# A change to a kernel

A Trainium2 kernel in raw Bass. Each change is traced through the code before it is run; then its result is given, and at the end why.

## The inputs

From the reference program:

~~~python
kernel_name = 'mk_sandwich_d4_jaxref_r8_647c21'
~~~

The reference program's inputs, by name, type and shape:

~~~text
L0_attn_x: float32 [8, 256, 128]
L0_attn_W_qk: float32 [128, 128]
L0_attn_W_v: float32 [128, 128]
L0_attn_alibi_slope: float32 [1]
L0_ffn_Wr: float32 [8, 128]
L0_ffn_br: float32 [8]
L0_ffn_W1: float32 [8, 512, 128]
L0_ffn_b1: float32 [8, 512]
L0_ffn_W2: float32 [8, 128, 512]
L0_ffn_b2: float32 [8, 128]
L0_ffn_ln_w: float32 [128]
L0_ffn_ln_b: float32 [128]
L1_attn_W_qkv: float32 [384, 128]
L1_attn_W_proj: float32 [128, 128]
L1_attn_b_proj: float32 [128]
L1_attn_ln_gamma: float32 [128]
L1_attn_ln_beta: float32 [128]
L1_attn_spatial_centers: float32 [128, 2]
L1_ffn_router_w: float32 [8, 128]
L1_ffn_router_bias: float32 [8]
L1_ffn_sw1: float32 [128, 256]
L1_ffn_sw3: float32 [128, 256]
L1_ffn_sw2: float32 [256, 128]
L1_ffn_ew1: float32 [8, 128, 128]
L1_ffn_ew2: float32 [8, 128, 128]
L2_attn_Wq: float32 [128, 128]
L2_attn_bq: float32 [128]
L2_attn_Wk: float32 [128, 128]
L2_attn_bk: float32 [128]
L2_attn_Wv: float32 [128, 128]
L2_attn_bv: float32 [128]
L2_attn_Wo: float32 [128, 128]
L2_attn_bo: float32 [128]
L2_ffn_shared_up: float32 [1, 128, 512]
L2_ffn_shared_down: float32 [1, 512, 128]
L2_ffn_routed_up: float32 [8, 128, 512]
L2_ffn_routed_down: float32 [8, 512, 128]
L2_ffn_router_w: float32 [128, 8]
L3_attn_W_in: float32 [128, 512]
L3_attn_conv_w: float32 [256, 4]
L3_attn_conv_b: float32 [256]
L3_attn_W_x: float32 [256, 129]
L3_attn_A_log: float32 [256, 64]
L3_attn_dt_bias: float32 [256]
L3_attn_D: float32 [256]
L3_attn_W_out: float32 [256, 128]
L3_ffn_Wr: float32 [128, 8]
L3_ffn_br: float32 [8]
L3_ffn_W1: float32 [8, 128, 512]
L3_ffn_b1: float32 [8, 512]
L3_ffn_W2: float32 [8, 512, 128]
L3_ffn_b2: float32 [8, 128]
~~~

## The kernel

This version passes the check below. Parts that the changes do not touch are left out, as marked.

~~~python
from contextlib import ExitStack
import numpy as np
import concourse.bass as bass
from concourse import mybir
ALU = mybir.AluOpType
ACT = mybir.ActivationFunctionType
F32 = mybir.dt.float32
BF16 = mybir.dt.bfloat16
AX_X = mybir.AxisListType.X
P = 128
D = 128
SEQ = 256
NSEQ = 8
GT = 512
GROUPS = NSEQ * SEQ // GT
TILES = GT // P
PAIR = GT // SEQ
HEADS = 16
HD = D // HEADS
QUAD = 32
HG = HEADS // 4
PARTS = 3
BLOCK = PARTS * HD
PRODUCTS = PARTS * BLOCK
E = 8
N_STATE = 64
HALVES = 2
TAPS = 4
LN_EPS = 1e-5
# ... lines 30 to 36 stand in the diff
    def __call__(self, instruction):
# ... lines 38 to 45 stand in the diff
SPLIT = 2 * (PARTS - 1)
TOP2 = 11
STEPS = {
    "a0": HEAD + PAIR + 1 + TILES + TAIL,
    "f0": HEAD + 1 + TOP2 + 5 + 1 + NORM + 2 + TAIL,
    "a1": HEAD + SPLIT + NORM + 2 + SPLIT + TILES + 2 + TAIL,
# ... lines 52 to 58 stand in the diff
    ctx = ExitStack()
    with ctx:
        def sb(name, shape, dt=F32):
            return ctx.enter_context(nc.sbuf_tensor(name, shape, dt))
        def sem(name):
            return ctx.enter_context(nc.semaphore(name))
        bank = ctx.enter_context(nc.psum_tensor("bank", [P, 8, 512], F32))
        stream = sb("stream", [P, GROUPS * TILES, D])
        normed = sb("normed", [P, TILES, D])
        normed_t = sb("normed_t", [P, GT])
# ... lines 69 to 72 left out
        var_eps = sb("var_eps", [P, TILES])
        rstd = sb("rstd", [P, TILES])
        minus_half = sb("minus_half", [P, TILES])
        ident = sb("ident", [P, P])
# ... lines 77 to 81 left out
        hidden_room = sb("hidden_room", [P, 8 * GT])
# ... lines 83 to 85 left out
        room_s = sb("room_s", [P, 2 * GT])
# ... lines 87 to 111 left out
        loaded = {k: sem(f"loaded_{k}") for k in ("x", "const", "a0", "f0", "a1", "f1", "a2", "f2", "a3", "f3")}
# ... lines 113 to 118 stand in the diff
        xt_ready = sem("xt_ready")
        normed_t_ready = sem("normed_t_ready")
# ... lines 121 to 133 stand in the diff
            total, apart, inner, outer = (spread_[:, n, :] for n in range(4))
            dve.tensor_tensor(total, stats[:, :, 1], stats[:, :, 4], ALU.add)
            dve.tensor_tensor(apart, stats[:, :, 1], stats[:, :, 4], ALU.subtract)
            link(dve.tensor_tensor(inner, stats[:, :, 2], stats[:, :, 5], ALU.add))
# ... lines 138 to 173 stand in the diff
        a0_v = a0_room[:, GT:2 * GT].rearrange("p (t d) -> p t d", d=D)
        a0_s, a0_p, a0_pt = (a0_room[:, 2 * GT + n * 3 * PAIR * P:2 * GT + (n + 1) * 3 * PAIR * P]
                             .rearrange("p (b c) -> p b c", b=PAIR) for n in range(3))
        a0_bias = sb("a0_bias", [P, 3 * P])
        row_max = sb("row_max", [P, TILES])
# ... lines 179 to 185 stand in the diff
                m = pe.matmul(bank[:, 1, i * D:(i + 1) * D], normed_t[:, i * P:(i + 1) * P], w["a0_w"][:, D:2 * D],
                              start=True, stop=True)
            m.then_inc(a0["v_psum"], 1)
            pe.wait_ge(a0["q"], g + 1)
# ... lines 190 to 194 left out
            for b in range(PAIR):
# ... lines 196 to 198 left out
                m.then_inc(a0["pt_psum"], 1)
            pe.wait_ge(a0["v"], g + 1)
            for b in range(PAIR):
                pe.wait_ge(a0["pt"], g * PAIR + b + 1)
                o = bank[:, 6, b * 2 * D:(b + 1) * 2 * D]
                pe.matmul(o[:, 0:D], a0_pt[:, b, 0:P], a0_v[:, 2 * b, :], start=True, stop=True)
# ... lines 205 to 212 stand in the diff
                act.wait_ge(a0["s"], (g * PAIR + b) * 2 + 2)
                for n, (lo, hi) in enumerate(((0, P), (P, 3 * P))):
                    r = 2 * b + n
                    act.activation(a0_p[:, b, lo:hi], a0_s[:, b, lo:hi], ACT.Exp, bias=row_max[:, r:r + 1],
                                   accum_out=row_sum[:, r:r + 1]).then_inc(a0["p"], 1)
# ... lines 218 to 226 stand in the diff
                dve.wait_ge(a0["s_psum"], g * PAIR + b + 1)
                link(dve.tensor_tensor(a0_s[:, b, :], bank[:, 2 + b, 0:3 * P], a0_bias[:, :], ALU.add))
                for n, (lo, hi) in enumerate(((0, P), (P, 3 * P))):
# ... lines 230 to 235 stand in the diff
            for i in range(TILES):
# ... lines 237 to 239 left out
        mh_room = room_s[:, :].rearrange("p (c t) -> p c t", c=2)
        mh_parts = sb("mh_parts", [P, 2, PARTS, GT], BF16)
# ... lines 242 to 246 left out
        pos_done = sem("pos_done")
        max_f = sb("max_f", [PARTS * QUAD, GT])
        max_b = sb("max_b", [PARTS * QUAD, GT], BF16)
# ... lines 250 to 257 stand in the diff
        a1_bias3 = sb("a1_bias3", [P, 3, BW], BF16)
# ... lines 259 to 262 left out
        dy_sem = sem("dy_sem")
        MH_SEMS = ("q_psum", "q", "q_parts", "k_psum", "k", "k_round", "k_left", "v_psum", "v", "written", "stacked",
                   "s_psum", "max", "max3", "maxt_psum", "max_parts", "st_psum",
                   "p", "ot_psum", "ot", "otb_psum", "on", "ont_psum", "ont", "proj")
# ... lines 267 to 279 stand in the diff
            m.then_inc(s["v_psum"], 1)
            rows = slice(0, PRODUCTS + PARTS) if masked else slice(0, PRODUCTS)
            pe.wait_ge(s["stacked"], (m0 + 1) * 16 * 2 * PARTS)
            pe.wait_ge(s["v"], m0 + 1)
# ... lines 284 to 356 left out
            for n in range(PAIR * HG):
# ... lines 358 to 363 stand in the diff
                for hg in range(HG):
                    m = pe.transpose(bank[:, i, hg * P:(hg + 1) * P], mh_ot[:, b * HG + hg, qt * P:(qt + 1) * P], ident[:, :])
                m.then_inc(s["otb_psum"], 1)
            for i in range(TILES):
                pe.wait_ge(s["on"], m0 * TILES + i + 1)
                m = pe.transpose(bank[:, 4, i * P:(i + 1) * P], mh_on[:, i, :, :].rearrange("p h d -> p (h d)"), ident[:, :])
            m.then_inc(s["ont_psum"], 1)
            pe.wait_ge(s["ont"], m0 + 1)
            for i in range(TILES):
# ... lines 373 to 398 stand in the diff
                    act.wait_ge(s["ot_psum"], m0 * PAIR * HG + n - 1)
                for j in range(4):
                    act.wait_ge(s["st_psum"], (m0 * PAIR * HG + n) * 4 + j + 1)
# ... lines 402 to 431 stand in the diff
            for n in range(TILES * 2):
                i, half = divmod(n, 2)
                dve.wait_ge(s["s_psum"], m0 * TILES * 2 + n + 1)
                keys = P * (i % 2 + 1) if masked else SEQ
                first = bank[:, 4 * half:4 * half + 4, :].rearrange("p b (c k) -> p (b c) k", c=2)[:, :, 0:keys]
# ... lines 437 to 439 left out
            dve.tensor_copy(mh_max[:, :, 1:PARTS, 0:HEADS],
                            mh_max[:, :, 0:1, 0:HEADS].to_broadcast([P, TILES, PARTS - 1, HEADS])).then_inc(s["max3"], 1)
            dve.wait_ge(s["maxt_psum"], m0 + 1)
            left = bank[0:PARTS * QUAD, 0, :]
            for part in range(PARTS - 1):
                link(dve.tensor_copy(max_b[:, :], left))
                link(dve.scalar_tensor_tensor(max_f[:, :], max_b[:, :], w["part_masks"][0:PARTS * QUAD, part:part + 1], left,
# ... lines 447 to 452 stand in the diff
                link(dve.reciprocal(mh_rec[:, i, :], parts[:, :, HD]))
                dve.tensor_tensor(mh_on[:, i, :, :], parts[:, :, 0:HD], mh_rec[:, i, :, None].to_broadcast([P, HEADS, HD]),
                                  ALU.mult).then_inc(s["on"], 1)
            dve.wait_ge(s["proj"], m0 + 1)
# ... lines 457 to 460 left out
            else:
# ... lines 462 to 474 stand in the diff
                             mh_parts[:, c, 0:last - first, :]).then_inc(s["written"], 16)
            sp.wait_ge(s["q_parts"], m0 + 1)
            to_scr(q_scr, 0, PARTS, 0)
            sp.wait_ge(s["k_round"], (m0 + 1) * PARTS)
# ... lines 479 to 484 stand in the diff
                      .then_inc(s["stacked"], 16)
        hidden = hidden_room[:, :].rearrange("p (i f t) -> p i f t", i=2, f=4)
# ... lines 487 to 492 left out
        gates = sb("gates", [P, TILES, E])
        gates_t = sb("gates_t", [E, GT])
# ... lines 495 to 499 left out
        moe = {k: {s: sem(f"{k}_{s}") for s in MOE_SEMS if k in ONLY.get(s, (k,))} for k in ("f0", "f1", "f2", "f3")}
# ... lines 501 to 506 left out
        def moe_tensor(pe, k, g):
# ... lines 508 to 514 stand in the diff
                              start=True, stop=True)
            m.then_inc(s["logit_psum"], 1)
            def up_to(i):
                n_tiles, gate = ex[i]
                n_up = 2 * n_tiles if k == "f1" and gate is None else n_tiles
                for f in range(n_up):
                    u = up_tiles(k, i) + f
                    if u >= 4:
                        if k == "f1" and u < 6:
                            pe.wait_ge(s["silu"], g * 2 + u - 4 + 1)
                        elif k == "f1" and u < 8:
# ... lines 526 to 531 stand in the diff
                n_tiles, _ = ex[i]
                h0 = hid_tiles(k, i)
                if k == "f1" and i == 0:
# ... lines 535 to 542 stand in the diff
                                      down[:, (h0 + f) * D:(h0 + f + 1) * D], start=f == 0, stop=f == n_tiles - 1)
                m.then_inc(s["down_psum"], 1)
            up_to(0)
# ... lines 546 to 552 stand in the diff
                    m.then_inc(s["gt_psum"], 1)
                    pe.wait_ge(s["gt"], g + 1)
                    for t_ in range(TILES):
# ... lines 556 to 566 stand in the diff
            elif k == "f2":
# ... lines 568 to 572 left out
            for i, (n_tiles, gate) in enumerate(ex):
                if k == "f1" and gate is None:
                    for f in range(n_tiles):
# ... lines 576 to 583 stand in the diff
                    func = ACT.Relu if k == "f3" else ACT.Gelu
                    if k in ("f0", "f3"):
                        m = act.activation(hidden[:, i % 2, f, :], bank[:, u % 4, :], func, bias=w[f"{k}_b1"][:, u:u + 1])
# ... lines 587 to 597 stand in the diff
                return a[:, :, None].to_broadcast([P, TILES, E])
# ... lines 599 to 608 left out
            if k in ("f0", "f3"):
                link(dve.tensor_tensor(logits[:, :, :], logit_psum, w[f"{k}_br"][:, :, :], ALU.add))
                top_two(logits[:, :, :])
                dve.tensor_tensor(top[:, 4, :], top[:, 1, :], top[:, 0, :], ALU.subtract).then_inc(s["exp_in"], 1)
# ... lines 613 to 615 left out
                link(dve.tensor_tensor(top[:, 3, :], top[:, 5, :], top[:, 2, :], ALU.mult))
# ... lines 617 to 629 stand in the diff
                link(dve.tensor_scalar(work[:, :, :], work[:, :, :], 1.0, None, ALU.add))
# ... lines 631 to 648 left out
            else:
                link(dve.tensor_reduce(top[:, 2, :], logit_psum, AX_X, ALU.max))
                dve.tensor_tensor(work[:, :, :], logit_psum, spread(top[:, 2, :]), ALU.subtract).then_inc(s["exp_in"], 1)
# ... lines 652 to 654 left out
                link(dve.tensor_tensor(logits[:, :, :], work[:, :, :], spread(top[:, 4, :]), ALU.mult))
# ... lines 656 to 666 stand in the diff
                        m = dve.tensor_copy(y[:, t_, :], part)
                    else:
                        m = dve.tensor_tensor(y[:, t_, :], part, normed[:, t_, :], ALU.add)
# ... lines 670 to 676 stand in the diff
            link.close()
        ROW = HALVES * GT
        SSM_SEMS = ("in_psum", "x_raw", "conv", "xc", "bc_psum", "dt_psum", "v", "e", "w1", "ln", "dt", "round", "left", "y0",
                    "bb", "cb", "decay", "c_sb", "dbx", "h", "hc", "y_part", "y_all", "yz", "proj")
        ss = {s: sem(f"a3_{s}") for s in SSM_SEMS}
# ... lines 682 to 687 left out
        dt_s, u_in = halves(rooms[3][:, 0:ROW]), halves(rooms[3][:, ROW:2 * ROW])
# ... lines 689 to 696 left out
        tmp_a, tmp_b, tmp_c = hs[:, 0, :, :], hs[:, 1, :, :], hc[:, 0, :, :]
# ... lines 698 to 704 stand in the diff
                  .then_inc(ss["in_psum"], 1)
            pe.wait_ge(ss["xc"], (g + 1) * HALVES)
            rows = PARTS * QUAD
# ... lines 708 to 739 left out
            with pe.Fori(1, N_STATE // 2 - 1) as m:
                for i in range(2):
                    spread_b(m * 2 + i, m, i)
                    collect(m * 2 + i - 2, i)
# ... lines 744 to 749 stand in the diff
                    m = pe.matmul(bank[:, 4, t_ * D:(t_ + 1) * D], xc[:, h, t_ * P:(t_ + 1) * P], w["a3_wout"][:, h, :],
# ... lines 751 to 757 stand in the diff
# ... lines 758 to 761 left out
            for h in range(HALVES):
                act.wait_ge(ss["conv"], g * HALVES + h + 1)
                act.activation(xc[:, h, :], u_in[:, h, :], ACT.Silu, bias=vec[:, h, CONV_B:CONV_B + 1]).then_inc(ss["xc"], 1)
            def round_parts(part):
                for c in range(4):
# ... lines 767 to 770 left out
                    source = bank[0:PARTS * QUAD, 4 + c, :] if part == 0 else bc_left[:, c, :]
# ... lines 772 to 780 left out
            def one(m, i, first):
# ... lines 782 to 784 left out
                for h in range(HALVES):
                    a = act.activation(decay[:, i, h, :].rearrange("p (b t) -> p b t", b=PAIR)[:, :, 1:],
                                       dt_s[:, h, :].rearrange("p (b t) -> p b t", b=PAIR)[:, :, 1:], ACT.Exp,
                                       scale=a_neg[:, h, bass.ds(m + i * QUAD, 1)])
# ... lines 789 to 792 left out
                act.activation(c_sb[:, i, :], bank[:, 6 + i, :], ACT.Copy).then_inc(ss["c_sb"], 1)
            for i in range(2):
                one(0, i, True)
# ... lines 796 to 801 stand in the diff
                pool.wait_ge(ss["c_sb"], g * N_STATE + n + 1)
                pool.tensor_tensor(hc[:, i, :, :], hs[:, i, :, :], c_sb[:, i:i + 1, :].to_broadcast([P, HALVES, GT]), ALU.mult)\
                    .then_inc(ss["hc"], 1)
            for i in range(2):
                one(i, i)
            with pool.Fori(1, N_STATE // 2) as n2:
# ... lines 808 to 816 stand in the diff
                for k in range(TAPS):
# ... lines 818 to 828 left out
            def take_parts(part):
                for c in range(4):
                    dve.wait_ge(ss["round"], g * 4 * PARTS + part * 4 + c + 1)
                    if part > 0:
                        dve.wait_ge(ss["left"], g * 4 * (PARTS - 1) + (part - 1) * 4 + c + 1)
                    source = bank[0:PARTS * QUAD, 4 + c, :] if part == 0 else bc_left[:, c, :]
                    dve.scalar_tensor_tensor(bc_left[:, c, :], bc_stack[:, c, :], w["part_masks"][0:PARTS * QUAD, part:part + 1],
                                             source, ALU.mult, ALU.add).then_inc(ss["left"], 1)
# ... lines 837 to 849 stand in the diff
# ... lines 850 to 873 left out
            for q in range(N_STATE - 4, N_STATE):
# ... lines 875 to 880 stand in the diff
# ... lines 881 to 906 left out
        def _(sp):
            for g in range(GROUPS):
                sp.dma_start(stream[:, g * TILES:(g + 1) * TILES, :], with_x[g]).then_inc(loaded["x"], 16)
            for k, names in LOADS.items():
                if k == "f3":
                    sp.wait_ge(moe["f0"]["down_psum"], GROUPS * E)
                for name in names:
                    to = tiles[name]
                    sp.dma_start(to[tuple([slice(None)] * len(to.shape))], t[name]).then_inc(loaded[k], 16)
            for k in ("a1", "a2"):
                if k == "a2":
                    sp.wait_ge(setup, SETUP_ALL)
                    sp.dma_start(pos_scr.rearrange("a h t -> h a t"), pos_b[:, :, :]).then_inc(pos_done, 16)
# ... lines 920 to 949 stand in the diff
            act.activation(a1_dist[:, :, :], a1_dist[:, :, :], ACT.Sqrt).then_inc(act_setup, 1)
            need(act, "a3")
# ... lines 952 to 965 stand in the diff
                        moe_scalar(act, k, g)
        @block.tensor
        def _(pe):
            pe.wait_ge(setup, SETUP_ALL)
            for k in blocks:
# ... lines 971 to 981 stand in the diff
                        moe_tensor(pe, k, g)
        @block.vector
        def _(dve):
# ... lines 985 to 1037 left out
            link(dve.tensor_scalar(w["a2_qkb"][:, 0:1], w["a2_qkb"][:, 0:1], float(HD) ** -0.5, None, ALU.mult))
# ... lines 1039 to 1044 left out
            for k in blocks:
                if k == "f3":
                    need(dve, "f3")
# ... lines 1048 to 1058 stand in the diff
                        moe_vector(dve, k, g)
def by_feature(mat):
    return mat.reshape(-1, HEADS, HD).transpose(0, 2, 1).reshape(-1, D)
def arrange(a):
# ... lines 1063 to 1065 left out
    def rows(*vs):
# ... lines 1067 to 1141 left out
~~~

## The check

Each version is built for the chip and then run in the instruction-level simulator with its race detector on. The run must end, and the outputs must be finite and agree with the reference within bounds. A version can fail by a data race, a semaphore race, a deadlock, NaN or inf, wrong values, a read of memory that it has not written, or a refusal by the build. The simulator fills memory that was never written with NaN and refuses most reads of bytes that still belong to an earlier tile.

## Change 1, to the kernel above

~~~diff
--- before.py
+++ after.py
@@ -30,7 +30,6 @@
 BW = P + 2
 MASKED = -1e30
 BELOW = -3e38
-TINY = 1e-30
 class Steps:
     def __init__(self, engine, sem, g, per):
         self.engine, self.sem, self.g, self.per, self.n = engine, sem, g, per, 0
@@ -38,8 +37,8 @@
         instruction.then_inc(self.sem, 1)
         self.n += 1
         self.engine.wait_ge(self.sem, self.g * self.per + self.n)
-    def close(self):
-        assert self.n == self.per, f"{self.n} linked steps, {self.per} stated"
+    def close(self, missing=0):
+        assert self.n + missing == self.per, f"{self.n} linked steps, {self.per} stated"
 HEAD = 3
 NORM = HEAD + 1
 TAIL = NORM + 1
@@ -52,7 +51,7 @@
     "f1": HEAD + 3 + TOP2 + 11 + TAIL,
     "a2": HEAD + SPLIT + SPLIT + TILES + 1 + TAIL,
     "f2": HEAD + 1 + 3 + TOP2 + 2 + TAIL,
-    "a3": HEAD + HALVES * (TAPS - 1) + HALVES + 4 + 1 + 1 + TAIL,
+    "a3": HEAD + HALVES * (TAPS - 1) + HALVES + 2 + 1 + 1 + TAIL,
     "f3": HEAD + 1 + TOP2 + 5 + 1 + TAIL,
 }
 def build(nc, t, out):
@@ -113,6 +112,8 @@
         setup = sem("setup")
         pool_setup = sem("pool_setup")
         act_setup = sem("act_setup")
+        head_var = sem("head_var")
+        head_rstd = sem("head_rstd")
         var_ready = sem("var_ready")
         rstd_ready = sem("rstd_ready")
         normed_ready = sem("normed_ready")
@@ -121,13 +122,17 @@
         stored = sem("stored")
         blocks = ("a0", "f0", "a1", "f1", "a2", "f2", "a3", "f3")
         steps = {k: sem(f"steps_{k}") for k in blocks}
-        norms_per = {k: 2 for k in blocks} | {"f0": 3, "a1": 3}
+        first_steps = sem("first_steps")
+        first_qk = sem("first_qk")
+        norms_per = {k: 1 for k in blocks} | {"f0": 2, "a1": 2}
         norms_before = {k: GROUPS * sum(norms_per[b] for b in blocks[:i]) for i, k in enumerate(blocks)}
         def norm_no(k, g, i):
             return norms_before[k] + g * norms_per[k] + i + 1
         def unit_no(k, g):
             return GROUPS * blocks.index(k) + g
-        def moments(dve, rows, eps, link):
+        def following(g):
+            return (g + 1) % GROUPS
+        def moments(dve, rows, eps, link, done):
             for i in range(TILES):
                 m = dve.bn_stats(stats[:, i, :], rows(i))
             link(m)
@@ -138,36 +143,44 @@
             dve.tensor_scalar(mean[:, :, 0], total, 0.5, None, ALU.mult)
             dve.tensor_scalar(inner, inner, 1.0 / D, eps, ALU.mult, ALU.add)
             link(dve.scalar_tensor_tensor(outer, apart, 0.25, apart, ALU.mult, ALU.mult))
-            dve.tensor_tensor(var_eps[:, :], inner, outer, ALU.add).then_inc(var_ready, 1)
+            dve.tensor_tensor(var_eps[:, :], inner, outer, ALU.add).then_inc(done, 1)
         def stream_tile(g, i):
             return stream[:, bass.ds(g * TILES + i, 1), :].rearrange("p a d -> p (a d)")
-        def head_vector(dve, k, g, link):
-            moments(dve, lambda i: stream_tile(g, i), LN_EPS, link)
-            dve.wait_ge(rstd_ready, norm_no(k, g, 0))
+        def head_moments(dve, g, link):
+            moments(dve, lambda i: stream_tile(g, i), LN_EPS, link, head_var)
+        def head_normalize(dve, u, g):
+            dve.wait_ge(head_rstd, u + 1)
             for i in range(TILES):
                 dve.tensor_scalar(normed[:, i, :], stream_tile(g, i), mean[:, i, :], rstd[:, i:i + 1],
                                   ALU.subtract, ALU.mult).then_inc(normed_ready, 1)
-        def head_tensor(pe, k, g):
+        def head_vector(dve, u, g, link):
+            head_moments(dve, g, link)
+            head_normalize(dve, u, g)
+        def head_pool(pool, u):
+            pool.wait_ge(head_var, u + 1)
+            pool.tensor_tensor(rstd[:, :], var_eps[:, :], minus_half[:, :], ALU.pow).then_inc(head_rstd, 1)
+        def head_tensor(pe, u, b):
             for i in range(TILES):
-                pe.wait_ge(normed_ready, unit_no(k, g) * TILES + i + 1)
-                pe.transpose(bank[:, 7, i * P:(i + 1) * P], normed[:, i, :], ident[:, :]).then_inc(xt_ready, 1)
-        def head_scalar(act, k, g):
-            act.wait_ge(xt_ready, unit_no(k, g) * TILES + TILES)
-            act.activation(normed_t[:, :], bank[:, 7, :], ACT.Copy).then_inc(normed_t_ready, 1)
+                pe.wait_ge(normed_ready, u * TILES + i + 1)
+                m = pe.transpose(bank[:, b, i * P:(i + 1) * P], normed[:, i, :], ident[:, :])
+            m.then_inc(xt_ready, 1)
+        def head_scalar(act, u, b):
+            act.wait_ge(xt_ready, u + 1)
+            act.activation(normed_t[:, :], bank[:, b, :], ACT.Copy).then_inc(normed_t_ready, 1)
         def norm_of(dve, k, g, i, source, eps, link):
-            moments(dve, lambda n: source[:, n, :], eps, link)
+            moments(dve, lambda n: source[:, n, :], eps, link, var_ready)
             dve.wait_ge(rstd_ready, norm_no(k, g, i))
             for n in range(TILES):
                 m = dve.tensor_scalar(y[:, n, :], source[:, n, :], mean[:, n, :], rstd[:, n:n + 1],
                                       ALU.subtract, ALU.mult)
             link(m)
+        def norm_pool(pool, k, g, i):
+            pool.wait_ge(var_ready, norm_no(k, g, i))
+            pool.tensor_tensor(rstd[:, :], var_eps[:, :], minus_half[:, :], ALU.pow).then_inc(rstd_ready, 1)
         def tail_vector(dve, k, g, link):
             norm_of(dve, k, g, norms_per[k] - 1, y, LN_EPS, link)
             rows = stream[:, bass.ds(g * TILES, TILES), :]
             link(dve.tensor_tensor(rows, rows, y[:, :, :], ALU.add))
-        def loop(engine, body):
-            with engine.Fori(0, GROUPS) as g:
-                body(g)
         a0 = {k: sem(f"a0_{k}") for k in ("q_psum", "q", "v_psum", "v", "s_psum", "s", "p", "pt_psum", "pt", "o_psum")}
         a0_room = hidden_room[:, 0:2 * GT + 9 * PAIR * P]
         a0_q = a0_room[:, 0:GT]
@@ -179,7 +192,6 @@
         row_sum = sb("row_sum", [P, TILES])
         row_rec = sb("row_rec", [P, TILES])
         def a0_tensor(pe, g):
-            head_tensor(pe, "a0", g)
             pe.wait_ge(normed_t_ready, unit_no("a0", g) + 1)
             pe.matmul(bank[:, 0, :], w["a0_w"][:, 0:D], normed_t[:, :], start=True, stop=True).then_inc(a0["q_psum"], 1)
             for i in range(TILES):
@@ -205,8 +217,8 @@
                 pe.matmul(o[:, D:2 * D], a0_pt[:, b, P:2 * P], a0_v[:, 2 * b, :], start=True, stop=False)
                 pe.matmul(o[:, D:2 * D], a0_pt[:, b, 2 * P:3 * P], a0_v[:, 2 * b + 1, :], start=False,
                           stop=True).then_inc(a0["o_psum"], 1)
+            head_tensor(pe, unit_no("a0", g) + 1, 7)
         def a0_scalar(act, g):
-            head_scalar(act, "a0", g)
             act.wait_ge(a0["q_psum"], g + 1)
             act.activation(a0_q[:, :], bank[:, 0, :], ACT.Copy, scale=float(D) ** -0.5).then_inc(a0["q"], 1)
             for b in range(PAIR):
@@ -218,9 +230,9 @@
             for b in range(PAIR):
                 act.wait_ge(a0["pt_psum"], g * PAIR + b + 1)
                 act.activation(a0_pt[:, b, :], bank[:, 4 + b, 0:3 * P], ACT.Copy).then_inc(a0["pt"], 1)
+            head_scalar(act, unit_no("a0", g) + 1, 7)
         def a0_vector(dve, g):
             link = Steps(dve, steps["a0"], g, STEPS["a0"])
-            head_vector(dve, "a0", g, link)
             dve.wait_ge(a0["v_psum"], g + 1)
             dve.tensor_copy(a0_v[:, :, :], bank[:, 1, :].rearrange("p (t d) -> p t d", d=D)).then_inc(a0["v"], 1)
             for b in range(PAIR):
@@ -230,6 +242,7 @@
                     r = 2 * b + n
                     dve.tensor_reduce(row_max[:, r:r + 1], a0_s[:, b, lo:hi], AX_X, ALU.max, negate=True)\
                        .then_inc(a0["s"], 1)
+            head_vector(dve, unit_no("a0", g) + 1, following(g), link)
             dve.wait_ge(a0["p"], (g * PAIR + PAIR) * 2)
             link(dve.reciprocal(row_rec[:, :], row_sum[:, :]))
             dve.wait_ge(a0["o_psum"], (g + 1) * PAIR)
@@ -250,8 +263,8 @@
         mh_p = hidden_room[:, :].rearrange("p (j c) -> p j c", j=8)
         mh_ot = rooms[1][:, :].rearrange("p (n q) -> p n q", q=SEQ)
         mh_rec = sb("mh_rec", [P, TILES, HEADS])
-        mh_on = room_s[:, 0:GT].rearrange("p (t h d) -> p t h d", t=TILES, h=HEADS)
-        mh_ont = room_s[:, GT:2 * GT]
+        mh_on = hidden_room[:, 0:GT].rearrange("p (t h d) -> p t h d", t=TILES, h=HEADS)
+        mh_ont = hidden_room[:, GT:2 * GT]
         q_scr = nc.dram_tensor("q_scr", [PARTS, HD, HEADS, GT], BF16).ap()
         k_scr = nc.dram_tensor("k_scr", [2 * PARTS - 1, HD, HEADS, GT], BF16).ap()
         pos_scr = nc.dram_tensor("pos_scr", [PARTS, HEADS, SEQ], BF16).ap()
@@ -267,13 +280,38 @@
         mh = {s: sem(f"mh_{s}") for s in MH_SEMS}
         def mh_unit(k, g):
             return g if k == "a1" else g + GROUPS
-        def mh_tensor(pe, k, g):
+        def qk_tensor(pe, k, g):
+            pe.wait_ge(normed_t_ready, unit_no(k, g) + 1)
+            for c, name in enumerate(("q", "k")):
+                pe.matmul(bank[:, 7 - c, :], w[f"{k}_w"][:, c * D:(c + 1) * D], normed_t[:, :], start=True, stop=True)\
+                  .then_inc(mh[f"{name}_psum"], 1)
+        def qk_scalar(act, k, g):
+            s, masked, m0 = mh, k == "a2", mh_unit(k, g)
+            for c, (name, scale) in enumerate((("q", float(HD) ** -0.5), ("k", 1.0))):
+                act.wait_ge(s[f"{name}_psum"], m0 + 1)
+                if masked:
+                    m = act.activation(mh_room[:, c, :], bank[:, 7 - c, :], ACT.Identity, bias=w["a2_qkb"][:, c:c + 1],
+                                       scale=scale)
+                else:
+                    m = act.activation(mh_room[:, c, :], bank[:, 7 - c, :], ACT.Copy, scale=scale)
+                m.then_inc(s[name], 1)
+        def round_keys(act, k, g, part):
+            m0 = mh_unit(k, g)
+            if part == 0:
+                act.wait_ge(mh["k"], m0 + 1)
+            else:
+                act.wait_ge(mh["k_left"], m0 * (PARTS - 1) + part)
+            act.activation(mh_parts[:, 1, part, :], mh_room[:, 1, :], ACT.Copy).then_inc(mh["k_round"], 1)
+        def split_queries(dve, k, g, link):
+            dve.wait_ge(mh["q"], mh_unit(k, g) + 1)
+            left = mh_room[:, 0, :]
+            for part in range(PARTS - 1):
+                link(dve.tensor_copy(mh_parts[:, 0, part, :], left))
+                link(dve.tensor_tensor(left, left, mh_parts[:, 0, part, :], ALU.subtract))
+            dve.tensor_copy(mh_parts[:, 0, PARTS - 1, :], left).then_inc(mh["q_parts"], 1)
+        def mh_tensor(pe, k, g, last):
             s, masked, m0, wt = mh, k == "a2", mh_unit(k, g), w[f"{k}_w"]
-            head_tensor(pe, k, g)
-            pe.wait_ge(normed_t_ready, unit_no(k, g) + 1)
-            for b, name in ((4, "q"), (5, "k")):
-                pe.matmul(bank[:, b, :], wt[:, (b - 4) * D:(b - 3) * D], normed_t[:, :], start=True, stop=True)\
-                  .then_inc(s[f"{name}_psum"], 1)
+            pe.wait_ge(s["k"], m0 + 1)
             for i in range(TILES):
                 m = pe.matmul(bank[:, 6, i * D:(i + 1) * D], normed_t[:, i * P:(i + 1) * P], wt[:, 2 * D:3 * D],
                               start=True, stop=True)
@@ -358,6 +396,10 @@
                 if n + 1 < PAIR * HG:
                     transposed_scores(n + 1)
                 weighted_values(n)
+                if n == 3:
+                    head_tensor(pe, unit_no(k, g) + 1, 6)
+                if n == 4 and not last:
+                    qk_tensor(pe, k, g + 1)
             for i in range(TILES):
                 b, qt = divmod(i, 2)
                 pe.wait_ge(s["ot"], m0 * PAIR * 2 + 2 * b + 2)
@@ -373,26 +415,8 @@
                 m = pe.matmul(bank[:, 5, i * D:(i + 1) * D], mh_ont[:, i * P:(i + 1) * P], wt[:, 3 * D:4 * D],
                               start=True, stop=True)
             m.then_inc(s["proj"], 1)
-        def mh_scalar(act, k, g):
+        def mh_scalar(act, k, g, last):
             s, masked, m0 = mh, k == "a2", mh_unit(k, g)
-            head_scalar(act, k, g)
-            act.wait_ge(s["q_psum"], m0 + 1)
-            if masked:
-                act.activation(mh_room[:, 0, :], bank[:, 4, :], ACT.Identity, bias=w["a2_qkb"][:, 0:1],
-                               scale=float(HD) ** -0.5).then_inc(s["q"], 1)
-            else:
-                act.activation(mh_room[:, 0, :], bank[:, 4, :], ACT.Copy, scale=float(HD) ** -0.5).then_inc(s["q"], 1)
-            act.wait_ge(s["k_psum"], m0 + 1)
-            if masked:
-                m = act.activation(mh_room[:, 1, :], bank[:, 5, :], ACT.Identity, bias=w["a2_qkb"][:, 1:2])
-            else:
-                m = act.activation(mh_room[:, 1, :], bank[:, 5, :], ACT.Copy)
-            m.then_inc(s["k"], 1)
-            act.wait_ge(s["k"], m0 + 1)
-            for part in range(PARTS):
-                if part > 0:
-                    act.wait_ge(s["k_left"], m0 * (PARTS - 1) + part)
-                act.activation(mh_parts[:, 1, part, :], mh_room[:, 1, :], ACT.Copy).then_inc(s["k_round"], 1)
             for n in range(PAIR * HG):
                 width = 3 * P if masked else 2 * SEQ
                 if n > 1:
@@ -402,30 +426,32 @@
                     act.activation(mh_p[:, 4 * (n % 2) + j, 0:width], bank[:, j, 0:width], ACT.Exp).then_inc(s["p"], 1)
                 if n % 2 and n > 1:
                     copy_ot(act, s, m0, n // 2 - 1)
+                if n == 4:
+                    head_scalar(act, unit_no(k, g) + 1, 6)
+                if not last:
+                    if n == 5:
+                        qk_scalar(act, k, g + 1)
+                    elif n > 5:
+                        round_keys(act, k, g + 1, n - 6)
             copy_ot(act, s, m0, PAIR * HG // 2 - 1)
+            if not last:
+                round_keys(act, k, g + 1, PARTS - 1)
             act.wait_ge(s["ont_psum"], m0 + 1)
             act.activation(mh_ont[:, :], bank[:, 4, :], ACT.Copy).then_inc(s["ont"], 1)
         def copy_ot(act, s, m0, m):
             act.wait_ge(s["ot_psum"], m0 * PAIR * HG + 2 * m + 2)
             act.activation(mh_ot[:, 2 * m:2 * m + 2, :].rearrange("p a b -> p (a b)"), bank[:, 4 + m % 2, :], ACT.Copy)\
                .then_inc(s["ot"], 1)
-        def mh_vector(dve, k, g):
+        def mh_vector(dve, k, g, last):
             s, masked, m0 = mh, k == "a2", mh_unit(k, g)
             link = Steps(dve, steps[k], g, STEPS[k])
-            head_vector(dve, k, g, link)
-            dve.wait_ge(s["q"], m0 + 1)
-            left = mh_room[:, 0, :]
-            for part in range(PARTS - 1):
-                link(dve.tensor_copy(mh_parts[:, 0, part, :], left))
-                link(dve.tensor_tensor(left, left, mh_parts[:, 0, part, :], ALU.subtract))
-            dve.tensor_copy(mh_parts[:, 0, PARTS - 1, :], left).then_inc(s["q_parts"], 1)
             dve.wait_ge(s["v_psum"], m0 + 1)
             for i in range(TILES):
                 m = dve.tensor_tensor(mh_v[:, i, :, 0:HD], bank[:, 6, i * D:(i + 1) * D].rearrange("p (h d) -> p h d", d=HD),
                                       w[f"{k}_rows"][:, 0:D].rearrange("p (h d) -> p h d", d=HD), ALU.add)
             m.then_inc(s["v"], 1)
             if k == "a1":
-                norm_of(dve, k, g, 1, normed, LN_EPS, link)
+                norm_of(dve, k, g, 0, normed, LN_EPS, link)
                 rows = w["a1_rows"]
                 link(dve.tensor_tensor(y[:, :, :], y[:, :, :], rows[:, None, D:2 * D].to_broadcast([P, TILES, D]), ALU.mult))
                 link(dve.tensor_tensor(y[:, :, :], y[:, :, :], rows[:, None, 2 * D:3 * D].to_broadcast([P, TILES, D]), ALU.add))
@@ -447,6 +473,9 @@
                                               ALU.mult, ALU.add))
                 left = max_f[:, :]
             dve.tensor_copy(max_b[:, :], left).then_inc(s["max_parts"], 1)
+            head_vector(dve, unit_no(k, g) + 1, following(g), link)
+            if not last:
+                split_queries(dve, k, g + 1, link)
             for i in range(TILES):
                 dve.wait_ge(s["otb_psum"], m0 * TILES + i + 1)
                 parts = bank[:, i, :].rearrange("p (h r) -> p h r", r=QUAD)
@@ -462,13 +491,13 @@
                 link(dve.tensor_tensor(y[:, :, :], bank[:, 5, :].rearrange("p (t d) -> p t d", d=D),
                                        w["a2_rows"][:, None, D:2 * D].to_broadcast([P, TILES, D]), ALU.add))
             tail_vector(dve, k, g, link)
-            link.close()
+            link.close(0 if not last else SPLIT)
         def mh_pool(pool, k, g):
             s, left, m0 = mh, mh_room[:, 1, :], mh_unit(k, g)
             for part in range(PARTS - 1):
                 pool.wait_ge(s["k_round"], m0 * PARTS + part + 1)
                 pool.tensor_tensor(left, left, mh_parts[:, 1, part, :], ALU.subtract).then_inc(s["k_left"], 1)
-        def mh_sync(sp, k, g):
+        def mh_sync(sp, k, g, first):
             s, m0 = mh, mh_unit(k, g)
             def to_scr(scr, first, last, c):
                 sp.dma_start(scr[first:last].rearrange("a i h t -> (i h) a t"),
@@ -479,6 +508,8 @@
             to_scr(k_scr, 0, PARTS, 1)
             to_scr(k_scr, PARTS, 2 * PARTS - 1, 1)
             sp.wait_ge(s["written"], (m0 + 1) * 16 * 3)
+            if not first:
+                sp.wait_ge(s["st_psum"], m0 * PAIR * HEADS)
             for r in range(PARTS):
                 for stack, scr in ((q_stack, q_scr[:]), (k_stack, k_scr[r:r + PARTS])):
                     sp.dma_start(stack[BLOCK * r:BLOCK * (r + 1)], scr.rearrange("a i h (b t) -> (a i) h b t", b=PAIR))\
@@ -508,7 +539,6 @@
             s, ex, up, down = moe[k], EXPERTS[k], w[f"{k}_up"], w[f"{k}_down"]
             n_shared = 4 if k == "f1" else 0
             own = up_tiles(k, len(ex)) - n_shared
-            head_tensor(pe, k, g)
             pe.wait_ge(normed_t_ready, unit_no(k, g) + 1)
             for i in range(TILES):
                 m = pe.matmul(bank[:, 6, i * E:(i + 1) * E], normed_t[:, i * P:(i + 1) * P], w[f"{k}_wr"][:, :],
@@ -526,6 +556,8 @@
                             pe.wait_ge(s["shared"], g * 2 + u - 6 + 1)
                         else:
                             pe.wait_ge(s["hidden"], g * own + u - 4 - n_shared + 1)
+                    elif u == 0:
+                        pe.wait_ge(s["hidden"], g * own)
                     pe.matmul(bank[:, u % 4, :], up[:, u * P:(u + 1) * P], normed_t[:, :], start=True, stop=True)\
                       .then_inc(s["up_psum"], 1)
             def down_from(i):
@@ -535,8 +567,7 @@
                     pe.wait_ge(s["shared"], (g + 1) * 2)
                 else:
                     pe.wait_ge(s["hidden"], g * own + up_tiles(k, i) + n_tiles - n_shared)
-                if i >= 2:
-                    pe.wait_ge(s["added"], g * len(ex) + i - 1)
+                pe.wait_ge(s["added"], g * len(ex) + max(i - 1, 0))
                 for t_ in range(TILES):
                     for f in range(n_tiles):
                         m = pe.matmul(bank[:, 4 + i % 2, t_ * D:(t_ + 1) * D], hidden[:, i % 2, f, t_ * P:(t_ + 1) * P],
@@ -546,7 +577,7 @@
             for i in range(len(ex)):
                 if i + 1 < len(ex):
                     up_to(i + 1)
-                if i == 0 and k in ("f0", "f3"):
+                if i == 3 and k in ("f0", "f3"):
                     pe.wait_ge(s["gates"], g + 1)
                     for t_ in range(TILES):
                         m = pe.transpose(bank[0:E, 7, t_ * P:(t_ + 1) * P], gates[:, t_, :], ident[:, :])
@@ -556,11 +587,12 @@
                         m = pe.matmul(bank[:, 6, t_ * D:(t_ + 1) * D], gates_t[:, t_ * P:(t_ + 1) * P], w[f"{k}_b2"][:, :],
                                       start=True, stop=True)
                     m.then_inc(s["b2_psum"], 1)
+                if i == len(ex) - 1:
+                    head_tensor(pe, unit_no(k, g) + 1, 7)
                 down_from(i)
         def moe_scalar(act, k, g):
             s, ex = moe[k], EXPERTS[k]
             ups = up_tiles(k, len(ex))
-            head_scalar(act, k, g)
             if k == "f1":
                 act.wait_ge(s["exp_in"], g + 1)
                 act.activation(work[:, :, :], logits[:, :, :], ACT.Exp, scale=-1.0).then_inc(s["exp_out"], 1)
@@ -576,8 +608,7 @@
                         act.wait_ge(s["up_psum"], g * ups + f + 1)
                         act.activation(silu1[:, f, :], bank[:, f, :], ACT.Silu).then_inc(s["silu"], 1)
                     continue
-                if i >= 2:
-                    act.wait_ge(s["down_psum"], g * len(ex) + i - 1)
+                act.wait_ge(s["down_psum"], g * len(ex) + max(i - 1, 0))
                 for f in range(n_tiles):
                     u = up_tiles(k, i) + f
                     act.wait_ge(s["up_psum"], g * ups + u + 1)
@@ -587,11 +618,11 @@
                     else:
                         m = act.activation(hidden[:, i % 2, f, :], bank[:, u % 4, :], func)
                     m.then_inc(s["hidden"], 1)
+            head_scalar(act, unit_no(k, g) + 1, 7)
         def moe_vector(dve, k, g):
             s, ex = moe[k], EXPERTS[k]
             ups = up_tiles(k, len(ex))
             link = Steps(dve, steps[k], g, STEPS[k])
-            head_vector(dve, k, g, link)
             dve.wait_ge(s["logit_psum"], g + 1)
             logit_psum = bank[:, 6, 0:TILES * E].rearrange("p (t e) -> p t e", e=E)
             def spread(a):
@@ -617,13 +648,6 @@
                 link(dve.tensor_tensor(hot1[:, :, :], hot1[:, :, :], spread(top[:, 2, :]), ALU.mult))
                 link(dve.tensor_tensor(hot2[:, :, :], hot2[:, :, :], spread(top[:, 3, :]), ALU.mult))
                 dve.tensor_tensor(gates[:, :, :], hot1[:, :, :], hot2[:, :, :], ALU.add).then_inc(s["gates"], 1)
-                dve.wait_ge(s["gt_psum"], g + 1)
-                dve.tensor_copy(gates_t[:, :], bank[0:E, 7, :]).then_inc(s["gt"], 1)
-                dve.wait_ge(s["b2_psum"], g + 1)
-                if k == "f0":
-                    link(dve.tensor_tensor(y[:, :, :], bank[:, 6, :].rearrange("p (t d) -> p t d", d=D), normed[:, :, :], ALU.add))
-                else:
-                    link(dve.tensor_copy(y[:, :, :], bank[:, 6, :].rearrange("p (t d) -> p t d", d=D)))
             elif k == "f1":
                 dve.tensor_copy(logits[:, :, :], logit_psum).then_inc(s["exp_in"], 1)
                 dve.wait_ge(s["exp_out"], g + 1)
@@ -656,11 +680,26 @@
                 top_two(logits[:, :, :])
                 link(dve.tensor_tensor(hot1[:, :, :], hot1[:, :, :], hot2[:, :, :], ALU.add))
                 link(dve.tensor_tensor(gates[:, :, :], logits[:, :, :], hot1[:, :, :], ALU.mult))
+            if k in ("f0", "f3"):
+                dve.wait_ge(s["gates"], g + 1)
             for i, (_, gate) in enumerate(ex):
+                if i == 3 and k in ("f0", "f3"):
+                    dve.wait_ge(s["gt_psum"], g + 1)
+                    dve.tensor_copy(gates_t[:, :], bank[0:E, 7, :]).then_inc(s["gt"], 1)
+                if i == 4 and k in ("f0", "f3"):
+                    dve.wait_ge(s["b2_psum"], g + 1)
+                    link(dve.tensor_tensor(y[:, :, :], bank[:, 6, :].rearrange("p (t d) -> p t d", d=D), y[:, :, :], ALU.add))
+                if i == len(ex) - 2:
+                    head_vector(dve, unit_no(k, g) + 1, following(g), link)
                 dve.wait_ge(s["down_psum"], g * len(ex) + i + 1)
                 for t_ in range(TILES):
                     part = bank[:, 4 + i % 2, t_ * D:(t_ + 1) * D]
-                    if gate is not None:
+                    if k == "f3" and i == 0:
+                        m = dve.tensor_scalar(y[:, t_, :], part, gates[:, t_, gate:gate + 1], None, ALU.mult)
+                    elif k == "f0" and i == 0:
+                        m = dve.scalar_tensor_tensor(y[:, t_, :], part, gates[:, t_, gate:gate + 1], normed[:, t_, :],
+                                                     ALU.mult, ALU.add)
+                    elif gate is not None:
                         m = dve.scalar_tensor_tensor(y[:, t_, :], part, gates[:, t_, gate:gate + 1], y[:, t_, :],
                                                      ALU.mult, ALU.add)
                     elif k == "f1":
@@ -670,7 +709,7 @@
                 m.then_inc(s["added"], 1)
                 dve.wait_ge(s["added"], g * len(ex) + i + 1)
             if k == "f0":
-                norm_of(dve, k, g, 1, y, 1e-12, link)
+                norm_of(dve, k, g, 0, y, 1e-12, link)
                 link(dve.tensor_tensor(y[:, :, :], y[:, :, :], w["f0_ln"][:, None, 0:D].to_broadcast([P, TILES, D]), ALU.mult))
                 link(dve.tensor_tensor(y[:, :, :], y[:, :, :], w["f0_ln"][:, None, D:2 * D].to_broadcast([P, TILES, D]), ALU.add))
             tail_vector(dve, k, g, link)
@@ -698,7 +737,6 @@
         vec = w["a3_vec"]
         DT_BIAS, CONV_B, SKIP = TAPS, TAPS + 1, TAPS + 2
         def ssm_tensor(pe, g):
-            head_tensor(pe, "a3", g)
             pe.wait_ge(normed_t_ready, unit_no("a3", g) + 1)
             for n in range(4):
                 pe.matmul(bank[:, n, :], w["a3_win"][:, n * P:(n + 1) * P], normed_t[:, :], start=True, stop=True)\
@@ -744,6 +782,7 @@
                     spread_c(m * 2 + i, m, i)
             for q in range(N_STATE - 4, N_STATE):
                 collect(q, q % 2)
+            head_tensor(pe, unit_no("a3", g) + 1, 2)
             pe.wait_ge(ss["yz"], (g + 1) * HALVES)
             for t_ in range(TILES):
                 for h in range(HALVES):
@@ -751,7 +790,6 @@
                                   start=h == 0, stop=h == HALVES - 1)
             m.then_inc(ss["proj"], 1)
         def ssm_scalar(act, g):
-            head_scalar(act, "a3", g)
             for h in range(HALVES):
                 act.wait_ge(ss["in_psum"], g * 4 + h + 1)
                 act.activation(x_raw[:, h, :, TAPS - 1:], bank[:, h, :].rearrange("p (b t) -> p b t", b=PAIR), ACT.Copy)\
@@ -796,6 +834,7 @@
             with act.Fori(1, N_STATE // 2) as m:
                 for i in range(2):
                     one(m, i, False)
+            head_scalar(act, unit_no("a3", g) + 1, 2)
         def ssm_pool(pool, g):
             def one(n, i):
                 pool.wait_ge(ss["h"], g * N_STATE + n + 1)
@@ -808,9 +847,9 @@
                 for i in range(2):
                     pool.wait_ge(ss["y_part"], g * N_STATE + n2 * 2 + i - 1)
                     one(n2 * 2 + i, i)
+            head_pool(pool, unit_no("a3", g) + 1)
         def ssm_vector(dve, g):
             link = Steps(dve, steps["a3"], g, STEPS["a3"])
-            head_vector(dve, "a3", g, link)
             for h in range(HALVES):
                 dve.wait_ge(ss["x_raw"], g * HALVES + h + 1)
                 acc = u_in[:, h, :].rearrange("p (b t) -> p b t", b=PAIR)
@@ -837,13 +876,12 @@
             dve.wait_ge(ss["e"], g + 1)
             dve.tensor_scalar(tmp_c, tmp_b, 1.0, None, ALU.add).then_inc(ss["w1"], 1)
             take_parts(0)
+            dve.wait_ge(ss["w1"], g + 1)
+            link(dve.scalar_tensor_tensor(tmp_b, tmp_c, 1.0, tmp_b, ALU.subtract, ALU.subtract))
             dve.wait_ge(ss["ln"], g + 1)
-            link(dve.tensor_scalar(tmp_c, tmp_c, 1.0, TINY, ALU.subtract, ALU.max))
-            link(dve.reciprocal(tmp_c, tmp_c))
-            link(dve.scalar_tensor_tensor(u_in[:, :, :], u_in[:, :, :], TINY, tmp_b, ALU.max, ALU.mult))
+            link(dve.tensor_tensor(tmp_c, u_in[:, :, :], tmp_b, ALU.subtract))
+            dve.scalar_tensor_tensor(dt_s[:, :, :], tmp_a, 0.0, tmp_c, ALU.max, ALU.add).then_inc(ss["dt"], 1)
             take_parts(1)
-            link(dve.tensor_tensor(tmp_c, u_in[:, :, :], tmp_c, ALU.mult))
-            dve.scalar_tensor_tensor(dt_s[:, :, :], tmp_a, 0.0, tmp_c, ALU.max, ALU.add).then_inc(ss["dt"], 1)
             dve.wait_ge(ss["dt"], g + 1)
             link(dve.tensor_tensor(u_in[:, :, :], dt_s[:, :, :], xc[:, :, :], ALU.mult))
             def products(q, r):
@@ -875,6 +913,7 @@
                 if q + 1 < N_STATE:
                     products(q + 1, (q + 1) % 4)
                 scan(q, q % 4)
+            head_vector(dve, unit_no("a3", g) + 1, following(g), link)
             dve.wait_ge(ss["y_part"], (g + 1) * N_STATE)
             for h in range(HALVES):
                 dve.tensor_tensor(xc[:, h, :], bank[:, h, :], zs[:, h, :], ALU.mult).then_inc(ss["yz"], 1)
@@ -920,30 +959,40 @@
                     sp.wait_ge(pos_done, 16)
                     for b in range(PAIR):
                         sp.dma_start(k_stack[POS_ROWS, :, b, :], pos_scr).then_inc(pos_done, 16)
-                with sp.Fori(0, GROUPS) as g:
-                    mh_sync(sp, k, g)
+                mh_sync(sp, k, 0, True)
+                with sp.Fori(1, GROUPS) as g:
+                    mh_sync(sp, k, g, False)
             sp.wait_ge(steps["f3"], GROUPS * STEPS["f3"])
             for g in range(GROUPS):
                 sp.dma_start(out_x[g], stream[:, g * TILES:(g + 1) * TILES, :]).then_inc(stored, 16)
             sp.wait_ge(stored, 16 * GROUPS)
+        def unit_pool(pool, k, g, last):
+            if k == "a3":
+                ssm_pool(pool, g)
+                norm_pool(pool, k, g, 0)
+                return
+            if k == "a1":
+                norm_pool(pool, k, g, 0)
+            head_pool(pool, unit_no(k, g) + 1)
+            if k in ("a1", "a2") and not last:
+                mh_pool(pool, k, g + 1)
+            if k == "f0":
+                norm_pool(pool, k, g, 0)
+            norm_pool(pool, k, g, norms_per[k] - 1)
         @block.gpsimd
         def _(pool):
             pool.memset(minus_half[:, :], -0.5).then_inc(pool_setup, 1)
             pool.wait_ge(setup, SETUP_MAX)
             pool.partition_all_reduce(far_all[:, :], far[:, :], P, bass.bass_isa.ReduceOp.max).then_inc(pool_setup, 1)
-            def norms(k, g, n, m):
-                for i in range(n, m):
-                    pool.wait_ge(var_ready, norm_no(k, g, i))
-                    pool.tensor_tensor(rstd[:, :], var_eps[:, :], minus_half[:, :], ALU.pow).then_inc(rstd_ready, 1)
             pool.wait_ge(pool_setup, 2)
+            head_pool(pool, 0)
             for k in blocks:
-                with pool.Fori(0, GROUPS) as g:
-                    norms(k, g, 0, 1)
-                    if k == "a3":
-                        ssm_pool(pool, g)
-                    elif k in ("a1", "a2"):
-                        mh_pool(pool, k, g)
-                    norms(k, g, 1, norms_per[k])
+                if k in ("a1", "a2"):
+                    mh_pool(pool, k, 0)
+                with pool.Fori(0, GROUPS - (k in ("a1", "a2"))) as g:
+                    unit_pool(pool, k, g, False)
+                if k in ("a1", "a2"):
+                    unit_pool(pool, k, GROUPS - 1, True)
         @block.scalar
         def _(act):
             act.wait_ge(setup, SETUP_SQUARES)
@@ -952,14 +1001,21 @@
             act.activation(a_neg[:, :, :], w["a3_alog"][:, :, :], ACT.Exp).then_inc(act_setup, 1)
             act.wait_ge(setup, SETUP_ALL)
             need(act, "f0", "a1", "a2")
+            head_scalar(act, 0, 7)
             for k in blocks:
                 if k == "f3":
                     need(act, "f3")
+                if k in ("a1", "a2"):
+                    qk_scalar(act, k, 0)
+                    for part in range(PARTS):
+                        round_keys(act, k, 0, part)
+                    with act.Fori(0, GROUPS - 1) as g:
+                        mh_scalar(act, k, g, False)
+                    mh_scalar(act, k, GROUPS - 1, True)
+                    continue
                 with act.Fori(0, GROUPS) as g:
                     if k == "a0":
                         a0_scalar(act, g)
-                    elif k in ("a1", "a2"):
-                        mh_scalar(act, k, g)
                     elif k == "a3":
                         ssm_scalar(act, g)
                     else:
@@ -971,11 +1027,20 @@
                 need(pe, k)
                 if k == "a2":
                     pe.wait_ge(pos_done, 16 * (1 + PAIR))
+                if k == "a0":
+                    head_tensor(pe, 0, 7)
+                else:
+                    before = blocks[blocks.index(k) - 1]
+                    pe.wait_ge(steps[before], GROUPS * STEPS[before] - (SPLIT if before in ("a1", "a2") else 0))
+                if k in ("a1", "a2"):
+                    qk_tensor(pe, k, 0)
+                    with pe.Fori(0, GROUPS - 1) as g:
+                        mh_tensor(pe, k, g, False)
+                    mh_tensor(pe, k, GROUPS - 1, True)
+                    continue
                 with pe.Fori(0, GROUPS) as g:
                     if k == "a0":
                         a0_tensor(pe, g)
-                    elif k in ("a1", "a2"):
-                        mh_tensor(pe, k, g)
                     elif k == "a3":
                         ssm_tensor(pe, g)
                     else:
@@ -1048,11 +1113,21 @@
                 if k == "a3":
                     dve.memset(x_raw[:, :, :, 0:TAPS - 1], 0.0).then_inc(dy_sem, 1)
                     dve.memset(rooms[4][:, :].rearrange("p (r t) -> p r t", t=SEQ)[:, :, 0:1], 0.0).then_inc(dy_sem, 1)
+                if k == "a0":
+                    first = Steps(dve, first_steps, 0, HEAD)
+                    head_vector(dve, 0, 0, first)
+                    first.close()
+                if k in ("a1", "a2"):
+                    first = Steps(dve, first_qk, 0 if k == "a1" else 1, SPLIT)
+                    split_queries(dve, k, 0, first)
+                    first.close()
+                    with dve.Fori(0, GROUPS - 1) as g:
+                        mh_vector(dve, k, g, False)
+                    mh_vector(dve, k, GROUPS - 1, True)
+                    continue
                 with dve.Fori(0, GROUPS) as g:
                     if k == "a0":
                         a0_vector(dve, g)
-                    elif k in ("a1", "a2"):
-                        mh_vector(dve, k, g)
                     elif k == "a3":
                         ssm_vector(dve, g)
                     else:
~~~

### Trace

1. Inventory, in diff order.
- `TINY` goes; `close(missing)`; `STEPS["a3"]` loses 2.
- New semaphores `head_var`, `head_rstd`, `first_steps`, `first_qk`; `norms_per` falls by one; `moments` takes its semaphore.
- Head split into helpers indexed by unit `u` and bank `b`; `xt_ready` once per unit.
- a0: the head of unit u+1 runs inside unit u (bank 7).
- mh: `mh_on`/`mh_ont` move to `hidden_room`; q/k for g+1 go to banks 7/6 during unit g; the head uses bank 6; SP gains a wait on `st_psum`.
- MoE: head near the end; gates transpose and b2 at i == 3; y starts from expert 0; new waits on `hidden`, `added`, `down_psum`.
- a3: head in bank 2; softplus rewritten.
- Drivers: Pool order in `unit_pool`, peeled last units, PE waits on `steps[before]`.

2. Link counts. `moments` links 3 times = HEAD. a3 had four softplus links and now has two (tmp_b, tmp_c); the constant says 2. f0/f3 lose the y link after b2 and gain one at i == 4. The last a1/a2 unit skips `split_queries`, SPLIT = 4 links, and `close` gets SPLIT. The semaphore then ends at GROUPS*STEPS - SPLIT, the value that PE waits for. `first_qk` runs 4 links at g=0, then 4 at g=1. All agree.

3. Pool against DVE on `rstd`. a1: DVE runs norm 0, head, tail; Pool runs `norm_pool(0)`, `head_pool`, `mh_pool`, `norm_pool(1)`. f0: head, norm 0, tail on both. Others: head, tail. Units 0 to 32 each get one `head_var` and one `head_rstd`. Pool overwrites `rstd` only after a later `moments`, whose links follow the earlier normalize on DVE's FIFO. The two semaphore families keep the counts apart.

4. Removing the head from the start of a unit lets PE begin unit g+1 while DVE is in the tail of g. Which banks does DVE still read then?
- a0: bank 6 (o). PE writes it again only after `pt`, which follows `p`, then DVE's `s` of g+1, after DVE's reads.
- mh: bank 5 (proj). The first writes are v in bank 6; score writes to banks 4-7 come after `pe.wait_ge(s["v"], m0 + 1)`, a DVE step of g+1.
- a3: bank 4 (proj). PE writes banks 0-3, then waits `xc`, which needs DVE's `conv` of g+1. Banks 0 and 1 are free by the `yz` wait.
- MoE: banks 4 and 5. `pe.wait_ge(s["added"], g * len(ex) + max(i - 1, 0))` at i=0 demands every addition of the previous unit; this replaces the order lost.

5. MoE up banks across units: at u == 0 PE waits `hidden >= g*own`, so ACT has read all of banks 0-3. The hidden slots: ACT waits `down_psum >= g*len` for i=0 and 1 (in f1, where DVE writes the slot at i=0, only for i=1). At g=0 these are zero, and the PE wait on `steps[before]` covers the earlier block.

6. Gates at i == 3, f0. PE issues `up_to(4)`, waits `gates`, transposes into bank 7, waits `gt`. DVE arrives at i=3 after `added` 3, which needs `down_psum` 3, already issued. It copies and signals `gt`. PE writes b2 to bank 6; DVE reads it at i=4. Is y initialised? Expert 0 writes it from `normed` (f0) or alone (f3), and DVE waits `added` before the b2 addition. `dve.wait_ge(s["gates"], g + 1)` covers the read of gates. The head overwrites `normed` at i = 6, after expert 0. Bank 7 is rewritten at i = 7, after `gt`; logits of g+1 rewrite bank 6 after `normed_t_ready`, which follows b2's read. The f1 and f2 expert lists are not printed, though E is 8.

7. Cycle at the MoE head? DVE reaches it after `added` len-2 and needs only Pool. PE waits for it at i = len-1, having issued every up matmul and down len-2. ACT reaches `head_scalar` after its last hidden tile, and the transposes follow all readers of `normed_t` on PE, where matmuls complete in order. No cycle appears.

8. mh, unit g, n = 0..7. PE n=3: weighted values, then head transposes into bank 6, whose v was read (`v`) and whose scores were reduced before `max3`. DVE heads after `max_parts`, before any `otb` wait. ACT n=4: exps, then `head_scalar`. PE n=4: q to bank 7, k to bank 6 after `normed_t_ready`. ACT n=5: q and k; n=6, 7 and after: key parts 0, 1, 2. Pool's `mh_pool(g+1)` follows its `head_pool` and serves `k_left`. DVE's split waits on `q` from n=5, which needs nothing later of DVE. Next unit v enters bank 6 only after `pe.wait_ge(s["k"], m0 + 1)`. This closes without a cycle.

9. Buffers reused early. `mh_parts` for g+1 is written after `stacked` of g, hence after `written`. `q_scr` of g+1 waits `q_parts`, downstream of `stacked`. The stacks: SP waits `st_psum >= m0*32`; a unit gives 8*4 = 32, so all stack reads of g are over. a2's first unit has no such wait, but its `q_parts` follows PE's wait on f1's steps.

10. `mh_on` and `mh_ont` now lie over mh_p slots 0 and 1. The last PE readers of those slots are n=6; `otb` transposes come after n=7, so DVE's write follows. The next exps into them wait `st_psum` of g+1, issued behind proj on PE. `mh_room` no longer holds either, so q and k of g+1 do not hit them.

11. a3 softplus. With w = tmp_c = 1+e, tmp_b becomes (w-1)-e, and tmp_c becomes ln(w) minus that rounding error. For tiny e, w=1 gives 0-(-e) = e; for larger e the missing 1/w alters a rounding-sized term. Values hold and no reciprocal remains. Does ACT's Ln still read tmp_b? Its line is left out; the DVE step that makes tmp_c signals `w1`, and the old code first altered tmp_c after `ln`, which fits Ln reading tmp_c. tmp_c is still overwritten after `ln`.

12. a3 head in bank 2: PE issues it after collect(63), which waits on products of every state; the spread banks are in omitted lines. Pool's `head_pool` follows its loop, and DVE heads after its last scan. `zs` of g+1 is written after `in_psum`, behind PE's `yz` wait.

13. `following(g)` uses `% GROUPS` on a loop value; the Trainium skill does not say whether the builder takes it. At g=3 it names group 0, whose tail was linked. Unit 32 only reads group 0.

14. Forecast: no fault found. The riskiest access is PE's early start on banks 4 and 5 while DVE finishes the previous unit; the `added` wait and, in mh, the `v` wait close it. What remains is in omitted a3 lines.

Verdict before the run: it passes the check (chance of passing: 82 in 100).

### Result

The version failed with a data race.

~~~text
RaceCondition: Single-core race (core 0)
READ(rooms_0) without proper synchronization with prior op WRITE(rooms_0) which is DVE instruction #1941, but this READ is only synchronized with DVE instructions through #1940.
Prior Instruction I-7209 : DVE Memset out=[dt.float32@rooms_0_set:[[4096, 128], [259, 4], [1, 3]]] mode=Const constant=0  update:S[dy_sem]++1
Current Instruction I-7221 : DVE TensorScalarPtr wait:S[a3_x_raw]>=R[DVE_tmp_7218] out=[dt.float32@rooms_0_set+3072:[[4096, 128], [1, 512]]] in=[dt.float32@rooms_0_set:[[4096, 128], [259, 2], [1, 256]], dt.float32@a3_vec_set:[[14, 128], [1, 1]]] op0=AluOpType.mult reverse0=False op1=AluOpType.bypass reverse1=False apply_transpose=False is_tensor_scalar_addr=False is_scalar_tensor_tensor=False is_tensor_tensor_scan=False negate_second_output=False  update:S[steps_a3]++1
~~~

## Trying a fix

The READ is the first convolution product of `ssm_vector`, I-7221, over `rooms_0`; it waits only for `a3_x_raw`. The prior WRITE, DVE instruction #1941, is I-7209, the memset of the pad columns `x_raw[:, :, :, 0:TAPS - 1]`. Its `dy_sem` increment has no wait before the read, so the known order ends at #1940. Change 1 removed `head_vector(dve, "a3", g, link)` from the start of the unit. Its links waited for DVE instructions after both memsets and thereby covered them. A repair can supply a DVE wait between the pads and the loop. The total of `dy_sem` rests on left-out lines, so part of the pad write is placed last and counted on `first_steps`, which stands at `HEAD` after a0. That wait covers all three memsets, including the one in `rooms[4]`, which had lost the same early cover.

~~~diff
--- before.py
+++ after.py
@@ -1112,6 +1112,8 @@
                     need(dve, "f3")
                 if k == "a3":
-                    dve.memset(x_raw[:, :, :, 0:TAPS - 1], 0.0).then_inc(dy_sem, 1)
+                    dve.memset(x_raw[:, :, :, 0:1], 0.0).then_inc(dy_sem, 1)
                     dve.memset(rooms[4][:, :].rearrange("p (r t) -> p r t", t=SEQ)[:, :, 0:1], 0.0).then_inc(dy_sem, 1)
+                    dve.memset(x_raw[:, :, :, 1:TAPS - 1], 0.0).then_inc(first_steps, 1)
+                    dve.wait_ge(first_steps, HEAD + 1)
                 if k == "a0":
                     first = Steps(dve, first_steps, 0, HEAD)
~~~

`first_steps` gets exactly three increments before a0, so the new one makes `HEAD + 1`, and the wait precedes every a3 read on DVE. The memsets write disjoint pad columns, `dy_sem` still gets two increments, and no semaphore or space is added. The patch itself carries little risk. The greater one is a second fault in the a3 softplus, the spread banks or f3, whose left-out lines the first message may have hidden. Chance of passing: 76 in 100.

The patched version passed the check.

The pass confirms that the missing wait on the `x_raw` pad memset was the fault, and that no second fault stood behind it in this check; the patched version was not run on a chip. The patch cures the fault. It costs one more memset and one wait on DVE ahead of the a3 loop, and the moved head stays as change 1 put it. The guard on the `rooms[4]` column was not tested alone.

## Why change 1 failed

The rule: a read needs a completion wait that covers the write before it, on the same engine too (there an explicit drain serves as well); a wait on a later instruction of the writing engine can be that wait. The head's `link` waits had supplied one by accident of place; `ss["x_raw"]` counts ACT's writes. The Trainium skill's VectorE page says DRAIN does not make such a read safe, but that one intervening DVE op removed the measured staleness. The `rooms[4]` memset intervened here, so harm on a chip is unclear.

The trace in hindsight. No step visited the two memsets before the a3 loop. Step 4 did ask what is lost by "Removing the head from the start of a unit", but it looked only at PSUM banks and at PE running ahead. Step 12 covered a3's own head and bank 2. The assumption left unchecked was that the head's links served only the head's own data.

The first convolution product itself is in a left-out line, but the printed code was enough to raise the doubt: the removed head was the first thing in `ssm_vector`, no printed wait on `dy_sem` follows the memsets, and ACT raises `ss["x_raw"]` for `x_raw[:, h, :, TAPS - 1:]`, the columns that the memset does not touch.

Listing the removed waits for the first trip would have led to the pair. Step 14's "no fault found" was false, and its "What remains is in omitted a3 lines" misled: the memset, the removed head and the `x_raw` wait are all printed. The links of step 2 and the 32 of step 9 hold.

To carry over. When a block with completion waits is moved out of a loop body, check what was issued on that engine just before the loop, a pad memset for instance, and name the wait that now covers it before its first read, on the same engine too.
